# A change to a kernel

A Trainium2 kernel in raw Bass. Each change is traced through the code before it is run; then its result is given, and at the end why.

## The inputs

From the reference program:

~~~python
kernel_name = 'mk_flamingo_gated_d1_seqx_r4_c52ec3'
~~~

The reference program's inputs, by name, type and shape:

~~~text
x: float32 [32, 128, 256]
ctx_1024: float32 [32, 128, 256]
g_xattn: float32 [1]
g_ffn: float32 [1]
L0_xattn_wq_w: float32 [256, 256]
L0_xattn_wq_b: float32 [256]
L0_xattn_wk_w: float32 [256, 256]
L0_xattn_wk_b: float32 [256]
L0_xattn_wv_w: float32 [256, 256]
L0_xattn_wv_b: float32 [256]
L0_xattn_fo_w: float32 [256, 256]
L0_xattn_fo_b: float32 [256]
L0_ffn_weight: float32 [256, 256]
~~~

## The kernel

This version passes the check below. Parts that the changes do not touch are left out, as marked.

~~~python
from contextlib import ExitStack
import concourse.bass as bass
from concourse import mybir
F32 = mybir.dt.float32
F32R = mybir.dt.float32r
ALU = mybir.AluOpType
ACT = mybir.ActivationFunctionType
AX_X = mybir.AxisListType.X
P = 128
HEADS = 16
GROUP = 4
MASKED = -1e30
LN_EPS = 1e-5
TERNARY_EPS = 1e-5
LAG = dict(ln1=0, turn=1, project=5, score=13, value=14, out=20, x1t=21, ffn=21)
CHUNKS = ((0, 1), (2, 3), (4,), (5,))
FIRST = LAG["score"]
AHEAD = 3
C_AHEAD = 2
SLOTS = 26
def gated_block(nc, x, ctx, g_xattn, g_ffn, wq, bq, wk, bk, wv, bv, wo, bo, wf, out, q_dram, k_dram, v_dram,
                attn_dram):
    B, L, D = x.shape
    HD = D // HEADS
    KC = D // P
    NT = B
    NG = NT // GROUP
    N = GROUP * L
    SQ = 4
    R = N // 8
    HV = HD + 1
    assert L == P and D == KC * P and HD == 16 and HEADS == 16 and NT % GROUP == 0 and R == 64
    STEPS = NT + LAG["ffn"]
    OPENED = FIRST - LAG["turn"]
    with ExitStack() as es:
        def sb(name, shape, dt=F32):
            return es.enter_context(nc.sbuf_tensor(name, shape, dt))
        def ps(name):
            return es.enter_context(nc.psum_tensor(name, [P, 512], F32))
        def sem(name):
            return es.enter_context(nc.semaphore(name))
        def sems(name, n):
            return [sem(f"{name}{i}") for i in range(n)]
# ... lines 44 to 46 left out
        xc_t = sb("xc_t", [P, 2, 2, 2 * KC, N], F32R)
# ... lines 48 to 84 left out
        gates_t = sb("gates_t", [P, 2])
        scal = sb("scal", [P, 8])
        p_tr = ps("p_tr")
        p_proj = [ps("p_proj0"), ps("p_proj1")]
        p_score = ps("p_score")
        p_tx = ps("p_tx")
        p_value = ps("p_value")
        p_out = ps("p_out")
        p_ffn = ps("p_ffn")
        p_turn, p_x1t = p_tx[:, 0:256], p_tx[:, 256:512]
        w_loaded = sems("w_loaded", 5)
        bias_loaded = [sem("k_bias_loaded"), sem("v_bias_loaded"), sem("q_bias_loaded")]
        gates_loaded = sem("gates_loaded")
        x_loaded = sems("x_loaded", 8)
        c_loaded = sems("c_loaded", 4)
        y_stored = sems("y_stored", 4)
        nat_written = [sem("k_written"), sem("v_written"), sem("q_written")]
# ... lines 102 to 110 left out
        const_ready = sem("const_ready")
        ones_ready = sem("ones_ready")
        q_bias_scaled = sem("q_bias_scaled")
        is_low_ready = sem("is_low_ready")
# ... lines 115 to 118 left out
        w_hi = sem("w_hi")
        abs_summed = sem("abs_summed")
        abs_total = sem("abs_total")
        setup_chain = sem("setup_chain")
        w_ready = sem("w_ready")
        wf_ready = sem("wf_ready")
# ... lines 125 to 138 left out
        wt_ready = sem("wt_ready")
        wt_meant = sem("wt_meant")
        xn_ready = sem("xn_ready")
        bias_added = sem("bias_added")
        xc_turned = sem("xc_turned")
        xc_hi = sem("xc_hi")
        xc_lo = sem("xc_lo")
        projected = sem("projected")
        nat_ready = sem("nat_ready")
        scored = sem("scored")
        max_done = sem("max_done")
        shift_done = sem("shift_done")
        probs_turned = sem("probs_turned")
# ... lines 152 to 167 left out
        wo_raw = attn_in[:, 0, 1, :].rearrange("p (c d) -> p c d", c=KC)
        w_bank = [p_out, p_ffn, p_value, p_out, p_ffn]
        bo_row = attn
        mean_row = attn_in[:, 1, 0, 0:P]
        ones_f = shifted[:, 0, 0:P]
        q_scale = float(HD) ** -0.5
        KINDS = ((wk_t, 1.0, KC, True), (wv_t, 1.0, KC, False), (wq_t, q_scale, 0, True))
        PAIRS = (("c", 0), ("c", 2), ("x", 0), ("x", 2), ("c", 4), ("c", 6), ("x", 4), ("x", 6))
        def pair_bank(j):
            return p_score if j % 2 else p_tr
        def tr_bank(t):
            return {9: p_tx, 10: p_value}.get(t, p_tr)
        def turns(t):
            return {0: 3, 1: 3, 2: 4, 3: 4, 4: 7, 5: 7, 6: 8, 7: 8}.get(t, t + 1)
        def c_turns(t):
            return {0: 1, 1: 1, 2: 2, 3: 2, 4: 5, 5: 5, 6: 6, 7: 6}.get(t, t + 1)
        def head_minor(w):
            return w.rearrange("p (c i d) -> p c d i", c=KC, i=HEADS)
        def scratch(dram, g):
            if dram is attn_dram:
                return dram[g:g + 1, :, :].rearrange("a p m -> (a p m)")
            n = NT // 2 // NG
            return dram[n * g:n * g + n, :, :, :].rearrange("a m p r -> (a m p r)")
        def chunk_rows(dram, g, c):
            return scratch(dram, g).rearrange("(k c p r) -> c p k r", k=8, c=KC, r=R)[c, :, :, :]
        def class_rows(dram, g, first, n):
            return scratch(dram, g).rearrange("(n f) -> n f", n=P)[first:first + n, :]
        def at(s, stage):
            n = s - LAG[stage]
            return n if 0 <= n < NT else None
        def begun(s, stage):
            return max(0, min(NT, s - LAG[stage] + 1))
        block = es.enter_context(nc.Block())
        @block.sync
        def _(sp):
            def load_x(t):
                if t >= 8:
                    sp.wait_ge(xn_ready, t - 7)
                if t >= SLOTS:
                    sp.wait_ge(y_stored[(t - SLOTS) % 4], 16 * ((t - SLOTS) // 4 + 1))
                sp.dma_start(x_all[:, t % SLOTS, :], x[t, :, :]).then_inc(x_loaded[t % 8], 16)
            def load_c(t):
                if t >= 4:
                    sp.wait_ge(xc_turned, c_turns(t - 4))
                sp.dma_start(c_in[:, t % 4, :], ctx[t, :, :]).then_inc(c_loaded[t % 4], 16)
            def load_weight(i):
                sp.dma_start(w_raw[i], weights[i].rearrange("(c p) d -> p c d", p=P)).then_inc(w_loaded[i], 16)
            def load_bias(i):
                for c in range(KC):
# ... lines 217 to 221 left out
                    sp.dma_start(bias_col[:, KC * i + c:KC * i + c + 1], col,
                                 allow_slow_non_contiguous=True).then_inc(bias_loaded[i], 16)
            def load_gates():
                sp.dma_start(bo_row[:, :], bo.rearrange("(a d) -> a d", a=1).to_broadcast([P, D])
                             ).then_inc(gates_loaded, 16)
                for i, g in enumerate((g_xattn, g_ffn)):
                    sp.dma_start(gates[:, i:i + 1],
                                 g.rearrange("(a d) -> a d", a=1).to_broadcast([P, 1])).then_inc(gates_loaded, 16)
            def read_q(g):
                sp.wait_ge(nat_written[2], 32 * (g + 1))
                if g >= 2:
                    sp.wait_ge(scored, GROUP * (g - 1))
                else:
                    sp.wait_ge(q_zeroed, g + 1)
                for a in range(2):
                    sp.dma_start(q_z[64 * a:64 * a + 64, g % 2, a, :, :].rearrange("p i r -> p (i r)"),
                                 class_rows(q_dram, g, 64 * a, 64)).then_inc(q_stacked[g % 2], 16)
            def read_k(g):
                sp.wait_ge(nat_written[0], 32 * (g + 1))
                if g >= 2:
                    sp.wait_ge(scored, GROUP * (g - 1))
                else:
                    sp.wait_ge(k_zeroed[g], 2)
                for b in range(GROUP):
                    for a in range(2):
                        h = 64 * a + 16 * b
                        sp.dma_start(k_z[h:h + 16, g % 2, b, :, :].rearrange("p i r -> p (i r)"),
                                     class_rows(k_dram, g, h, 16)).then_inc(k_stacked[g % 2], 16)
            def read_v(g):
                sp.wait_ge(nat_written[1], 32 * (g + 1))
                if g >= 2:
                    sp.wait_ge(value_done, GROUP * (g - 1))
                else:
                    sp.wait_ge(v_zeroed[g], 2)
                for b in range(GROUP):
                    sp.dma_start(v_z[32 * b:32 * b + 32, g % 2, b, 0:HD, :].rearrange("p d r -> p (d r)"),
                                 class_rows(v_dram, g, 32 * b, 32)).then_inc(v_stacked[g % 2], 16)
            def write_attn(g):
                sp.wait_ge(attn_turned, GROUP * (g + 1))
                sp.dma_start(attn_dram[g, :, :], attn_t[:, g % 2, :, :].rearrange("p i r -> p (i r)")
                             ).then_inc(attn_written, 16)
# ... lines 263 to 269 left out
            def store(f):
                sp.wait_ge(y_ready, f + 1)
                sp.dma_start(out[f, :, :], x_all[:, f % SLOTS, :]).then_inc(y_stored[f % 4], 16)
            def step(s):
                a = s - LAG["value"]
                if a >= GROUP and a % GROUP == 0 and a // GROUP <= NG:
                    read_attn(a // GROUP - 1)
                if AHEAD <= s + AHEAD < NT:
                    load_x(s + AHEAD)
                if AHEAD <= s + C_AHEAD < NT:
                    load_c(s + C_AHEAD)
                f = at(s - 1, "ffn")
                if f is not None:
                    store(f)
                n = s - LAG["project"]
                if s == FIRST + 2:
                    read_v(1)
                if n >= 2 * GROUP and n % GROUP == 3 and n // GROUP < NG:
                    read_k(n // GROUP)
                if n >= 3 * GROUP and n % GROUP == 0 and n // GROUP <= NG:
                    read_v(n // GROUP - 1)
                    read_q(n // GROUP - 1)
                if 0 <= a < NT and a % GROUP == GROUP - 1:
                    write_attn(a // GROUP)
            load_c(1)
            load_weight(0)
            load_c(3)
            load_x(1)
            load_x(3)
            load_weight(1)
            load_weight(2)
            load_bias(0)
            for t in range(4, 8):
                load_x(t)
            load_c(4)
            load_c(5)
            load_bias(1)
            load_bias(2)
            load_c(6)
            load_c(7)
            load_weight(3)
            load_weight(4)
            load_gates()
            for t in range(8, 12):
                load_x(t)
            read_k(0)
            load_c(8)
            load_c(9)
            load_c(10)
            load_c(11)
            load_x(12)
            read_v(0)
            read_q(0)
            for t in range(13, FIRST + AHEAD):
                load_x(t)
            read_k(1)
            load_c(12)
            load_c(13)
            load_c(14)
            read_q(1)
            for s in range(FIRST, STEPS + 1):
                step(s)
            for i in range(4):
                sp.wait_ge(y_stored[i], 16 * (NT // 4))
        @block.gpsimd
        def _(pool):
# ... lines 336 to 347 left out
            def fill_q(slot):
                pool.memset(q_z[:, slot, :, :, :], 0.0).then_inc(q_zeroed, 1)
            def fill_k(slot, half):
                pool.memset(k_z[:, slot, 2 * half:2 * half + 2, :, :], 0.0).then_inc(k_zeroed[slot], 1)
            def fill_v(slot, half):
                pool.memset(v_z[:, slot, 2 * half:2 * half + 2, :, :], 0.0).then_inc(v_zeroed[slot], 1)
            def order_wo():
                pool.wait_ge(w_loaded[3], 16)
                nc.gpsimd.tensor_copy(wo_raw.rearrange("p c (d i) -> p c d i", i=HEADS),
                                      w_raw[3].rearrange("p c (i d) -> p c d i", i=HEADS)).then_inc(wo_ordered, 1)
            def spreads1(t, n):
                i = t % 8
                pool.wait_ge(mv1_done, t + n)
                nc.gpsimd.tensor_scalar(var1[:, i:i + n], mv1[:, i:i + n, 1], LN_EPS, None, ALU.add
                                        ).then_inc(var1_done, n)
                pool.wait_ge(var1_done, t + n)
                nc.gpsimd.tensor_tensor(rstd1[:, i:i + n], var1[:, i:i + n], neg_half[:, 0:n], ALU.pow
                                        ).then_inc(rstd1_done, n)
                pool.wait_ge(rstd1_done, t + n)
                if n == 1:
                    nc.gpsimd.tensor_scalar(base1[:, i:i + 1], mv1[:, i, 0:1], rstd1[:, i:i + 1], -1.0, ALU.mult,
                                            ALU.mult).then_inc(base1_done, 1)
                else:
                    nc.gpsimd.tensor_tensor(mr1[:, i:i + n], mv1[:, i:i + n, 0], rstd1[:, i:i + n], ALU.mult
                                            ).then_inc(mr1_done, n)
                    pool.wait_ge(mr1_done, t + n)
                    nc.gpsimd.tensor_scalar(base1[:, i:i + n], mr1[:, i:i + n], -1.0, None, ALU.mult
                                            ).then_inc(base1_done, n)
            def normal1(t):
                i = t % 8
                pool.wait_ge(x_loaded[t % 8], 16 * (t // 8 + 1))
                if t >= 4:
                    pool.wait_ge(xc_turned, turns(t - 4))
                pool.wait_ge(base1_done, t + 1)
                nc.gpsimd.tensor_scalar(xn[:, t % 4, :], x_all[:, t % SLOTS, :], rstd1[:, i:i + 1], base1[:, i:i + 1],
                                        ALU.mult, ALU.add).then_inc(xn_ready, 1)
            def gains2(o):
                i = o % 2
# ... lines 386 to 390 left out
                if o == 0:
                    pool.wait_ge(setup_chain, 4)
                if o >= 2:
                    pool.wait_ge(y_ready, o - 1)
# ... lines 395 to 397 left out
            def add_bias(o):
                if o == 0:
                    pool.wait_ge(bo_ready, 1)
                pool.wait_ge(xn_ready, o + 1)
                nc.gpsimd.tensor_tensor(x_all[:, o % SLOTS, :], x_all[:, o % SLOTS, :], bo_gated[:, :], ALU.add
                                        ).then_inc(bias_added, 1)
            def step(s):
                t = at(s, "ln1")
                if t is not None:
                    spreads1(t, 1)
                    normal1(t)
                o = at(s, "out")
                if o is not None:
                    gains2(o)
                o = s + 5 - LAG["out"]
                if 0 <= o < NT:
                    add_bias(o)
                if FIRST <= s < FIRST + 2:
                    fill_v(1, s - FIRST)
            fill_k(0, 0)
            fill_k(0, 1)
            fill_q(0)
            fill_q(1)
            spreads1(0, 4)
            for t in range(4):
                normal1(t)
            fill_k(1, 0)
            order_wo()
            spreads1(4, 4)
            for t in range(4, 8):
                normal1(t)
            fill_k(1, 1)
            spreads1(8, 4)
            for t in range(8, 12):
                normal1(t)
            spreads1(12, 1)
            normal1(12)
            for s in range(FIRST, STEPS):
                step(s)
        @block.scalar
        def _(act):
            def load_c(t):
                act.dma_start(c_in[:, t, :], ctx[t, :, :]).then_inc(c_loaded[t], 16)
            def load_x(t):
                act.dma_start(x_all[:, t, :], x[t, :, :]).then_inc(x_loaded[t], 16)
            def weight_hi(i):
                w, scale, _, minor = KINDS[i]
                act.wait_ge(w_transposed, i + 1)
                src = w_bank[i][:, :]
                to = w[:, 0, :, :].rearrange("p c d -> p (c d)")
                if minor:
                    src = head_minor(src)
                    to = to.rearrange("p (c d i) -> p c d i", c=KC, i=HEADS)
                act.activation(to, src, ACT.Copy, scale=scale).then_inc(w_hi, 1)
            def weights_of():
                act.wait_ge(w_transposed, 4)
                act.activation(wo_t[:, :], w_bank[3][:, :], ACT.Copy).then_inc(w_hi, 1)
                act.wait_ge(w_loaded[4], 16)
                act.activation(wt[:, :],
                               w_raw[4].rearrange("p c d -> p (c d)"), ACT.Abs,
                               accum_out=scal[:, 0:1]).then_inc(abs_summed, 1)
            def gates_of():
                act.wait_ge(gates_loaded, 48)
                act.activation(gates_t[:, :], gates[:, :], ACT.Tanh).then_inc(gates_tanh, 1)
                act.wait_ge(gates_tanh, 1)
                act.activation(bo_gated[:, :], bo_row[:, :], ACT.Copy, scale=gates_t[:, 0:1]).then_inc(bo_ready, 1)
            def write_chunk(g, c):
                act.wait_ge(nat_ready, 6 * g + c + 1)
                act.dma_start(chunk_rows((k_dram, v_dram, q_dram)[c // KC], g, c % KC),
                              nat[:, c, :].rearrange("p (k r) -> p k r", r=R)).then_inc(nat_written[c // KC], 16)
            def keep_chunk(g, c):
                i = 6 * g + c
                act.wait_ge(projected, i + 1)
                if g == 0:
                    if c // KC < 2:
                        act.wait_ge(bias_loaded[c // KC], 16 * KC)
                    else:
                        act.wait_ge(q_bias_scaled, 1)
                if g > 0:
                    act.wait_ge(nat_written[c // KC], 32 * g)
                src, to = p_proj[i % 2][:, :], nat[:, c, :]
                if KINDS[c // KC][3]:
                    src = src.rearrange("p (q h y) -> p h q y", q=SQ, h=8)
                    to = to.rearrange("p (h q y) -> p h q y", q=SQ, h=8)
                else:
                    src = src.rearrange("p (w h y) -> p h w y", w=8, h=8)
                    to = to.rearrange("p (h w y) -> p h w y", w=8, h=8)
                act.activation(to, src, ACT.Identity, bias=bias_col[:, c:c + 1]).then_inc(nat_ready, 1)
                write_chunk(g, c)
            def pair_hi(j):
                what, t = PAIRS[j]
                b = 0 if what == "x" else KC
                act.wait_ge(xc_turned, j + 1)
                to = xc_t[:, t // GROUP, 0, b:b + KC, t % GROUP * L:t % GROUP * L + 2 * L]
                act.activation(to.rearrange("p k (t l) -> p k t l", t=2),
                               pair_bank(j)[:, :].rearrange("p (t k l) -> p k t l", t=2, k=KC), ACT.Copy
                               ).then_inc(xc_hi, 1)
            def tile_hi(t):
                g, o = t // GROUP, t % GROUP * L
                act.wait_ge(xc_turned, t + 1)
                if g >= 2:
                    act.wait_ge(projected, 6 * (g - 1))
                act.activation(xc_t[:, g % 2, 0, :, o:o + L], tr_bank(t)[:, :].rearrange("p (b l) -> p b l", b=2 * KC),
                               ACT.Copy).then_inc(xc_hi, 1)
            def step(s):
                o = at(s, "x1t")
                if o is not None:
                    act.wait_ge(x1_turned, o + 1)
                    if o >= 2:
                        act.wait_ge(ffn_done, o - 1)
                    act.activation(x1_t[:, o % 2, 0, :], p_x1t, ACT.Copy).then_inc(x1_hi, 1)
                t = at(s, "turn")
                if t is not None:
                    tile_hi(t)
                n = at(s, "project")
                chunks = () if n is None else CHUNKS[n % GROUP]
                e = at(s, "score")
                if e is not None:
                    act.wait_ge(probs_turned, e + 1)
                    if e == 0:
                        act.wait_ge(masks_ready, 2)
                    if e >= 2:
                        act.wait_ge(value_done, e - 1)
                    for half in range(2):
                        act.activation(probs_t[:, e % 2, :, half, :],
                                       p_turn.rearrange("p (k i) -> p k i", i=HEADS), ACT.Exp,
                                       bias=half_bias[:, half:half + 1]).then_inc(exp_done, 1)
                for c in chunks:
                    keep_chunk(n // GROUP, c)
            for t in (0, 2):
                load_c(t)
            for t in (0, 2):
                load_x(t)
            act.wait_ge(ones_ready, 1)
            act.activation(scal[:, 7:8], ones_f[:, 0:1], ACT.Copy).then_inc(warmed, 1)
            pair_hi(0)
            weight_hi(0)
            pair_hi(1)
            weight_hi(1)
            keep_chunk(0, 0)
            keep_chunk(0, 1)
            weight_hi(2)
            pair_hi(2)
            pair_hi(3)
            keep_chunk(0, 2)
            keep_chunk(0, 3)
            pair_hi(4)
            keep_chunk(0, 4)
            pair_hi(5)
            keep_chunk(0, 5)
            keep_chunk(1, 0)
            pair_hi(6)
            keep_chunk(1, 1)
            pair_hi(7)
            keep_chunk(1, 2)
            weights_of()
            keep_chunk(1, 3)
            tile_hi(8)
            keep_chunk(1, 4)
            tile_hi(9)
            keep_chunk(1, 5)
            tile_hi(10)
            tile_hi(11)
            gates_of()
            for s in range(FIRST, STEPS):
                step(s)
        @block.vector
        def _(dve):
            def fill_v(slot, half):
                dve.memset(v_z[:, slot, 2 * half:2 * half + 2, :, :], 0.0).then_inc(v_zeroed[slot], 1)
            def ones_v(slot):
                dve.wait_ge(v_zeroed[slot], 2)
                for b in range(GROUP):
                    dve.memset(v_z[32 * b:32 * b + 32, slot, b, HD, :], 1.0).then_inc(v_ones[slot], 1)
            def weight_lo(i):
                w, scale, _, minor = KINDS[i]
                dve.wait_ge(w_hi, i + 1)
                for kc in range(KC):
                    src = w_bank[i][:, kc * D:kc * D + D]
                    hi, lo = w[:, 0, kc, :], w[:, 1, kc, :]
                    if minor:
                        src = src.rearrange("p (i d) -> p d i", i=HEADS)
                        hi, lo = (v.rearrange("p (d i) -> p d i", i=HEADS) for v in (hi, lo))
                    dve.scalar_tensor_tensor(out=lo, in0=src, scalar=scale, in1=hi.bitcast(F32),
                                             op0=ALU.mult, op1=ALU.subtract).then_inc(w_ready, 1)
            def scale_q_bias():
                dve.wait_ge(bias_loaded[2], 16 * KC)
                dve.tensor_scalar(bias_col[:, 2 * KC:3 * KC], bias_col[:, 2 * KC:3 * KC], q_scale, None, ALU.mult
                                  ).then_inc(q_bias_scaled, 1)
            def masks():
                dve.wait_ge(const_ready, 6)
                dve.tensor_reduce(is_low[:, :], in_class[:, :].rearrange("p (b s) -> p s b", s=2)[:, 1:2, :], AX_X,
                                  ALU.add).then_inc(is_low_ready, 1)
                dve.wait_ge(is_low_ready, 1)
                dve.tensor_scalar(half_bias[:, 0:1], is_low[:, :], MASKED, None, ALU.mult).then_inc(masks_ready, 1)
                dve.tensor_scalar(half_bias[:, 1:2], is_low[:, :], -1.0, -MASKED, ALU.add, ALU.mult
                                  ).then_inc(masks_ready, 1)
            def ternary(part):
                above, below = x1_t[:, 0, :, :], x1_t[:, 1, :, :]
                above, below = (v.rearrange("p x d -> p (x d)") for v in (above, below))
                if part == 0:
                    dve.wait_ge(gates_tanh, 1)
                    dve.wait_ge(abs_total, 1)
                    dve.tensor_scalar(scal[:, 1:2], p_out[:, 0:1], 1.0 / (D * D), TERNARY_EPS, ALU.mult, ALU.max
                                      ).then_inc(setup_chain, 1)
                    dve.wait_ge(setup_chain, 1)
                    dve.tensor_scalar(scal[:, 2:3], scal[:, 1:2], 0.5, None, ALU.mult).then_inc(setup_chain, 1)
                    dve.tensor_scalar(scal[:, 3:4], scal[:, 1:2], -0.5, None, ALU.mult).then_inc(setup_chain, 1)
                    dve.tensor_tensor(scal[:, 4:5], scal[:, 1:2], gates_t[:, 1:2], ALU.mult).then_inc(setup_chain, 1)
                elif part == 1:
                    dve.wait_ge(setup_chain, 4)
                    dve.wait_ge(w_transposed, 5)
                    dve.tensor_scalar(above, w_bank[4][:, :], scal[:, 2:3], None, ALU.is_gt).then_inc(setup_chain, 1)
                elif part == 2:
                    dve.tensor_scalar(below, w_bank[4][:, :], scal[:, 3:4], None, ALU.is_lt).then_inc(setup_chain, 1)
                elif part == 3:
                    dve.wait_ge(setup_chain, 6)
                    dve.tensor_tensor(wt[:, :], above.bitcast(F32), below.bitcast(F32), ALU.subtract).then_inc(wt_ready, 1)
                else:
                    dve.wait_ge(wt_meant, 1)
                    dve.tensor_tensor(wf_t[:, :].rearrange("p (c d) -> p c d", c=KC),
                                      wt[:, :].rearrange("p (c d) -> p c d", c=KC),
                                      p_ffn[:, 0:D].rearrange("p (a d) -> p a d", a=1).to_broadcast([P, KC, D]),
                                      ALU.subtract).then_inc(wf_ready, 1)
            def statistics1(t, n):
                for u in range(t, t + n):
                    dve.wait_ge(x_loaded[u % 8], 16 * (u // 8 + 1))
                    if u >= 8:
                        dve.wait_ge(mv1_done, u - 7)
                    dve.bn_stats(stats1[:, u % 8, :], x_all[:, u % SLOTS, :]).then_inc(stats1_done, 1)
                dve.wait_ge(stats1_done, t + n)
                for u in range(t, t + n):
                    if u >= 8:
                        dve.wait_ge(xn_ready, u - 7)
                    dve.bn_aggr(mv1[:, u % 8, :], stats1[:, u % 8, :]).then_inc(mv1_done, 1)
            def pair_lo(j):
                what, t = PAIRS[j]
                b = 0 if what == "x" else KC
                dve.wait_ge(xc_hi, j + 1)
                part = [xc_t[:, t // GROUP, i, b:b + KC, t % GROUP * L:t % GROUP * L + 2 * L].rearrange(
                    "p k (t l) -> p k t l", t=2) for i in range(2)]
                dve.tensor_tensor(part[1], pair_bank(j)[:, :].rearrange("p (t k l) -> p k t l", t=2, k=KC),
                                  part[0].bitcast(F32), ALU.subtract).then_inc(xc_lo, 1)
            def tile_lo(t):
                g, o = t // GROUP, t % GROUP * L
                dve.wait_ge(xc_hi, t + 1)
                dve.tensor_tensor(xc_t[:, g % 2, 1, :, o:o + L], tr_bank(t)[:, :].rearrange("p (b l) -> p b l", b=2 * KC),
                                  xc_t[:, g % 2, 0, :, o:o + L].bitcast(F32), ALU.subtract).then_inc(xc_lo, 1)
            def step(s):
                f = at(s - 1, "ffn")
                if f is not None:
                    dve.wait_ge(ffn_done, f + 1)
                    dve.wait_ge(gain2_done, f + 1)
                    dve.scalar_tensor_tensor(out=x_all[:, f % SLOTS, :], in0=p_ffn[:, 0:D],
                                             scalar=gain2[:, f % 2:f % 2 + 1],
                                             in1=x_all[:, f % SLOTS, :], op0=ALU.mult, op1=ALU.add).then_inc(y_ready, 1)
                t = at(s, "ln1")
                if t is not None:
                    statistics1(t, 1)
                e = at(s, "score")
                if e is not None:
                    scores = p_score[:, 0:256].rearrange("p (k j) -> p k j", j=HEADS)
                    dve.wait_ge(scored, e + 1)
                    dve.tensor_reduce(row_max[:, :], scores, AX_X, ALU.max).then_inc(max_done, 1)
                    dve.wait_ge(max_done, e + 1)
                    if e >= 2:
# ... lines 664 to 668 left out
                if v is not None:
# ... lines 670 to 674 left out
                    dve.tensor_tensor(attn[:, :].rearrange("p (k d) -> p k d", d=HD), out3[:, :, 0:HD],
                                      recip[:, :].rearrange("p (k a) -> p k a", a=1).to_broadcast([P, 16, HD]),
                                      ALU.mult).then_inc(attn_kept, 1)
                o = at(s, "x1t")
                if o is not None:
# ... lines 680 to 692 left out
                if t is not None:
                    tile_lo(t)
                o = at(s, "out")
                if o is not None:
                    dve.wait_ge(out_done, o + 1)
                    dve.wait_ge(bias_added, o + 1)
                    dve.scalar_tensor_tensor(out=x_all[:, o % SLOTS, :], in0=p_out[:, 0:D], scalar=gates_t[:, 0:1],
                                             in1=x_all[:, o % SLOTS, :], op0=ALU.mult, op1=ALU.add).then_inc(x1_ready, 1)
                    dve.wait_ge(x1_ready, o + 1)
                    if o >= 2:
# ... lines 703 to 705 left out
                    dve.bn_aggr(mv2[:, o % 2, :], stats2[:, o % 2, :]).then_inc(mv2_done, 1)
                if s == FIRST + 2:
                    ones_v(1)
                if FIRST < s <= FIRST + 5:
                    ternary(s - FIRST - 1)
            dve.memset(ones_f[:, :], 1.0).then_inc(ones_ready, 1)
            fill_v(0, 0)
            fill_v(0, 1)
            pair_lo(0)
            weight_lo(0)
            pair_lo(1)
            statistics1(0, 4)
            weight_lo(1)
            statistics1(4, 4)
            weight_lo(2)
            scale_q_bias()
            pair_lo(2)
            pair_lo(3)
            masks()
            ones_v(0)
            pair_lo(4)
            pair_lo(5)
            statistics1(8, 4)
            pair_lo(6)
            pair_lo(7)
            statistics1(OPENED, 1)
            for t in range(8, OPENED):
                tile_lo(t)
            for s in range(FIRST, STEPS + 1):
                step(s)
        @block.tensor
        def _(pe):
            def turn_weight(i):
                pe.wait_ge(w_loaded[i], 16)
                if i == 3:
                    pe.wait_ge(wo_ordered, 1)
                w = wo_raw if i == 3 else w_raw[i]
                for kc in range(KC):
                    for oc in range(KC):
                        o = kc * D + oc * P
                        last = pe.transpose(w_bank[i][:, o:o + P], w[:, oc, kc * P:kc * P + P], ident[:, :])
                last.then_inc(w_transposed, 1)
            def scores(e):
                g, u = e // GROUP, e % GROUP
                if u == 0:
                    pe.wait_ge(q_stacked[g % 2], 16 * 2 * (g // 2 + 1))
                    pe.wait_ge(k_stacked[g % 2], 16 * 8 * (g // 2 + 1))
                if e == 0:
                    pe.wait_ge(xc_lo, len(PAIRS))
                else:
                    pe.wait_ge(shift_done, e)
                cols = p_score[:, 0:256].rearrange("p (z b s j) -> p z s b j", z=2, b=GROUP, s=2)
                for s2 in range(2):
                    for sl in range(2):
                        for sq in range(SQ):
                            r = 16 * sq + 8 * sl + 4 * s2 + u
                            last = pe.matmul(cols[32 * sq:32 * sq + 32, s2, sl, :, :],
                                             q_z[:, g % 2, :, :, :].rearrange("p a i r -> p (a i) r")[:, :, r],
                                             k_z[:, g % 2, :, :, :].rearrange("p b i r -> p (b i) r")[:, :, r],
                                             start=True, stop=True)
                last.then_inc(scored, 1)
            def turn_probs(s, e):
                pe.wait_ge(shift_done, e + 1)
                if e >= 1:
                    pe.wait_ge(exp_done, 2 * e)
                else:
                    pe.wait_ge(xc_lo, 10)
                if begun(s, "x1t") > 0:
                    pe.wait_ge(x1_lo, begun(s, "x1t"))
                for s2 in range(2):
                    last = pe.transpose(p_turn[:, P * s2:P * s2 + P], shifted[:, e % 2, P * s2:P * s2 + P], ident[:, :])
                last.then_inc(probs_turned, 1)
            def values(v):
# ... lines 779 to 784 left out
                if v >= 1:
                    pe.wait_ge(attn_kept, v)
                else:
                    pe.wait_ge(xc_lo, 11)
                cells = p_value[:, 0:16 * HV].rearrange("p (z b a d) -> p z a b d", z=2, b=GROUP, a=2)
                for s2 in range(2):
                    for a in range(2):
                        for sq in range(SQ):
                            r = 16 * sq + 8 * a + 4 * s2 + u
                            last = pe.matmul(cells[32 * sq:32 * sq + 32, s2, a, :, :],
                                             probs_t[:, v % 2, 8 * s2 + 2 * sq + a, :, :].rearrange("p x i -> p (x i)"),
                                             v_z[:, g % 2, :, :, :].rearrange("p b d r -> p (b d) r")[:, :, r],
                                             start=True, stop=True)
                last.then_inc(value_done, 1)
            PARTS = ((0, 0), (0, 1), (1, 0))
            def project(g, c):
                i = 6 * g + c
                if g == 0 and c % KC == 0:
                    pe.wait_ge(w_ready, c + KC)
                if g >= 2:
                    if c == 0:
                        pe.wait_ge(xc_lo, GROUP * (g + 1))
                elif c % KC == 0:
                    pe.wait_ge(xc_lo, (c_turns if c < 2 * KC else turns)(GROUP * g + 3))
                if i >= 2:
                    pe.wait_ge(nat_ready, i - 1)
                w, _, src, _ = KINDS[c // KC]
                o = c % KC * P
                for kc in range(KC):
                    for ws, ms in PARTS:
                        last = pe.matmul(p_proj[i % 2][:, :], w[:, ws, kc, o:o + P], xc_t[:, g % 2, ms, src + kc, :],
                                         start=(kc == 0 and (ws, ms) == PARTS[0]),
                                         stop=(kc == KC - 1 and (ws, ms) == PARTS[-1]))
                last.then_inc(projected, 1)
            def turn_pair(j):
                what, t = PAIRS[j]
                if j == 0:
                    pe.wait_ge(const_ready, 4)
                if j >= 2:
                    pe.wait_ge(xc_lo, j - 1)
                for u in range(t, t + 2):
                    if what == "x":
                        pe.wait_ge(xn_ready, u + 1)
                        src = xn[:, u % 4, :]
                    else:
                        pe.wait_ge(c_loaded[u % 4], 16 * (u // 4 + 1))
                        src = c_in[:, u % 4, :]
                    for kc in range(KC):
                        o = (u - t) * KC * L + kc * L
                        last = pe.transpose(pair_bank(j)[:, o:o + L], src[:, kc * P:kc * P + P], ident[:, :])
                last.then_inc(xc_turned, 1)
            def turn_tile(t):
                pe.wait_ge(xn_ready, t + 1)
                pe.wait_ge(c_loaded[t % 4], 16 * (t // 4 + 1))
                if t == 10:
                    pe.wait_ge(w_ready, 3 * KC)
                elif t != 9:
                    pe.wait_ge(xc_lo, {8: 7, 11: 9}.get(t, t))
                for i in range(2 * KC):
                    src = xn[:, t % 4, i * P:i * P + P] if i < KC else c_in[:, t % 4, (i - KC) * P:(i - KC) * P + P]
                    last = pe.transpose(tr_bank(t)[:, i * L:(i + 1) * L], src, ident[:, :])
                last.then_inc(xc_turned, 1)
            def mean_weights():
                pe.wait_ge(mean_ready, 1)
                pe.wait_ge(wt_ready, 1)
                for kc in range(KC):
                    last = pe.matmul(p_ffn[:, 0:D], mean_row[:, :], wt[:, kc * D:(kc + 1) * D], start=(kc == 0),
                                     stop=(kc == KC - 1))
                last.then_inc(wt_meant, 1)
            def sum_abs():
                pe.wait_ge(abs_summed, 1)
                pe.wait_ge(ones_ready, 1)
                pe.wait_ge(w_hi, 4)
                pe.matmul(p_out[:, 0:1], ones_f[:, :], scal[:, 0:1], start=True, stop=True).then_inc(abs_total, 1)
            def step(s):
                e = at(s, "score")
                if e is not None:
                    scores(e)
                v = at(s, "value")
                if v is not None:
                    values(v)
                o = at(s, "x1t")
                if o is not None:
                    pe.wait_ge(x1_ready, o + 1)
                    if o >= 1:
                        pe.wait_ge(x1_lo, o)
                    if begun(s - 1, "score") > 0:
                        pe.wait_ge(exp_done, 2 * begun(s - 1, "score"))
                    for kc in range(KC):
                        last = pe.transpose(p_x1t[:, kc * L:(kc + 1) * L], x_all[:, o % SLOTS, kc * P:kc * P + P], ident[:, :])
                    last.then_inc(x1_turned, 1)
                t = at(s, "turn")
                if t is not None:
                    turn_tile(t)
                o = at(s, "out")
                if o is not None:
                    g, q = o // GROUP, o % GROUP
                    if q == 0:
                        pe.wait_ge(attn_loaded[g % 2], 16 * KC * (g // 2 + 1))
                    if o >= 1:
                        pe.wait_ge(x1_ready, o)
                    else:
                        pe.wait_ge(wf_ready, 1)
                    for kc in range(KC):
                        last = pe.matmul(p_out[:, 0:D], attn_in[:, g % 2, kc, q * P:q * P + P],
                                         wo_t[:, kc * D:(kc + 1) * D], start=(kc == 0), stop=(kc == KC - 1))
                    last.then_inc(out_done, 1)
                n = at(s, "project")
                chunks = () if n is None else CHUNKS[n % GROUP]
                for c in chunks[:1]:
                    project(n // GROUP, c)
                if e is not None:
                    turn_probs(s, e)
                for c in chunks[1:]:
                    project(n // GROUP, c)
                f = at(s, "ffn")
                if f is not None:
                    pe.wait_ge(x1_lo, f + 1)
                    if f >= 1:
                        pe.wait_ge(y_ready, f)
                    for kc in range(KC):
                        for part in range(2):
                            last = pe.matmul(p_ffn[:, 0:D], x1_t[:, f % 2, part, kc * L:(kc + 1) * L],
                                             wf_t[:, kc * D:(kc + 1) * D], start=(kc + part == 0),
                                             stop=(kc == KC - 1 and part == 1))
                    last.then_inc(ffn_done, 1)
                if s == FIRST + 4:
                    mean_weights()
            turn_pair(0)
            turn_weight(0)
            turn_pair(1)
            project(0, 0)
            turn_weight(1)
            project(0, 1)
            turn_weight(2)
            project(0, 2)
            turn_pair(2)
            turn_pair(3)
            project(0, 3)
            turn_pair(4)
            project(0, 4)
            turn_pair(5)
            project(0, 5)
            project(1, 0)
            turn_pair(6)
            project(1, 1)
            turn_pair(7)
            project(1, 2)
            pe.wait_ge(w_ready, KC)
            turn_weight(3)
            pe.wait_ge(w_ready, 2 * KC)
            turn_weight(4)
            project(1, 3)
            turn_tile(8)
            project(1, 4)
            turn_tile(9)
            project(1, 5)
            turn_tile(10)
            sum_abs()
            turn_tile(11)
            for s in range(FIRST, STEPS):
                step(s)
_INS = ["x", "ctx_1024", "g_xattn", "g_ffn", "L0_xattn_wq_w", "L0_xattn_wq_b", "L0_xattn_wk_w", "L0_xattn_wk_b",
        "L0_xattn_wv_w", "L0_xattn_wv_b", "L0_xattn_fo_w", "L0_xattn_fo_b", "L0_ffn_weight"]
def kernel(**inputs):
    import concourse.bacc as _bacc
# ... lines 951 to 954 left out
    for name in _INS:
        a = _np.ascontiguousarray(inputs[name])
        arrays[f"in_{name}"] = a
        args.append(nc.dram_tensor(f"in_{name}", a.shape, mybir.dt.from_np(a.dtype), kind="ExternalInput").ap())
    args.append(nc.dram_tensor("out_x", inputs["x"].shape, F32, kind="ExternalOutput").ap())
    batches, tokens, dim = inputs["x"].shape
    for name, shape in (("q", (batches // 2, 4 * dim // P, P, tokens // 2)),
# ... lines 962 to 964 left out
        args.append(nc.dram_tensor(f"scratch_{name}", shape, F32, kind="Internal").ap())
# ... lines 966 to 969 left out
~~~

## The check

Each version is built for the chip and then run in the instruction-level simulator with its race detector on. The run must end, and the outputs must be finite and agree with the reference within bounds. A version can fail by a data race, a semaphore race, a deadlock, NaN or inf, wrong values, a read of memory that it has not written, or a refusal by the build. The simulator fills memory that was never written with NaN and refuses most reads of bytes that still belong to an earlier tile.

## Change 1, to the kernel above

~~~diff
--- before.py
+++ after.py
@@ -92,6 +92,7 @@
         p_out = ps("p_out")
         p_ffn = ps("p_ffn")
         p_turn, p_x1t = p_tx[:, 0:256], p_tx[:, 256:512]
+        p_abs = p_score[:, 256:257]
         w_loaded = sems("w_loaded", 5)
         bias_loaded = [sem("k_bias_loaded"), sem("v_bias_loaded"), sem("q_bias_loaded")]
         gates_loaded = sem("gates_loaded")
@@ -172,15 +173,18 @@
         ones_f = shifted[:, 0, 0:P]
         q_scale = float(HD) ** -0.5
         KINDS = ((wk_t, 1.0, KC, True), (wv_t, 1.0, KC, False), (wq_t, q_scale, 0, True))
-        PAIRS = (("c", 0), ("c", 2), ("x", 0), ("x", 2), ("c", 4), ("c", 6), ("x", 4), ("x", 6))
+        PAIRS = (("c", 0), ("c", 2), ("c", 4), ("c", 6), ("x", 0), ("x", 2), ("x", 4), ("x", 6))
+        PLACES = ((0, 0), (0, 1), (0, 2), (0, 3), (1, 0), (1, 1), (0, 4), (0, 5), (1, 2), (1, 3), (1, 4), (1, 5))
+        def place(g, c):
+            return PLACES.index((g, c)) if g < 2 else 6 * g + c
         def pair_bank(j):
-            return p_score if j % 2 else p_tr
+            return (p_tr, p_score, p_tx)[j % 3]
         def tr_bank(t):
-            return {9: p_tx, 10: p_value}.get(t, p_tr)
+            return {8: p_tx, 10: p_value, 11: p_out}.get(t, p_tr)
         def turns(t):
-            return {0: 3, 1: 3, 2: 4, 3: 4, 4: 7, 5: 7, 6: 8, 7: 8}.get(t, t + 1)
+            return 5 + t // 2 if t < 8 else t + 1
         def c_turns(t):
-            return {0: 1, 1: 1, 2: 2, 3: 2, 4: 5, 5: 5, 6: 6, 7: 6}.get(t, t + 1)
+            return 1 + t // 2 if t < 8 else t + 1
         def head_minor(w):
             return w.rearrange("p (c i d) -> p c d i", c=KC, i=HEADS)
         def scratch(dram, g):
@@ -312,19 +316,18 @@
             load_gates()
             for t in range(8, 12):
                 load_x(t)
+            for t in range(8, 12):
+                load_c(t)
             read_k(0)
-            load_c(8)
-            load_c(9)
-            load_c(10)
-            load_c(11)
             load_x(12)
             read_v(0)
+            load_x(13)
+            load_x(14)
             read_q(0)
-            for t in range(13, FIRST + AHEAD):
-                load_x(t)
+            load_c(12)
+            load_x(15)
+            load_c(13)
             read_k(1)
-            load_c(12)
-            load_c(13)
             load_c(14)
             read_q(1)
             for s in range(FIRST, STEPS + 1):
@@ -421,15 +424,15 @@
             spreads1(0, 4)
             for t in range(4):
                 normal1(t)
-            fill_k(1, 0)
-            order_wo()
             spreads1(4, 4)
             for t in range(4, 8):
                 normal1(t)
-            fill_k(1, 1)
+            order_wo()
             spreads1(8, 4)
             for t in range(8, 12):
                 normal1(t)
+            fill_k(1, 0)
+            fill_k(1, 1)
             spreads1(12, 1)
             normal1(12)
             for s in range(FIRST, STEPS):
@@ -462,11 +465,11 @@
                 act.wait_ge(gates_tanh, 1)
                 act.activation(bo_gated[:, :], bo_row[:, :], ACT.Copy, scale=gates_t[:, 0:1]).then_inc(bo_ready, 1)
             def write_chunk(g, c):
-                act.wait_ge(nat_ready, 6 * g + c + 1)
+                act.wait_ge(nat_ready, place(g, c) + 1)
                 act.dma_start(chunk_rows((k_dram, v_dram, q_dram)[c // KC], g, c % KC),
                               nat[:, c, :].rearrange("p (k r) -> p k r", r=R)).then_inc(nat_written[c // KC], 16)
             def keep_chunk(g, c):
-                i = 6 * g + c
+                i = place(g, c)
                 act.wait_ge(projected, i + 1)
                 if g == 0:
                     if c // KC < 2:
@@ -537,28 +540,24 @@
             keep_chunk(0, 0)
             keep_chunk(0, 1)
             weight_hi(2)
+            keep_chunk(0, 2)
             pair_hi(2)
+            keep_chunk(0, 3)
             pair_hi(3)
-            keep_chunk(0, 2)
-            keep_chunk(0, 3)
             pair_hi(4)
+            pair_hi(5)
+            keep_chunk(1, 0)
+            keep_chunk(1, 1)
             keep_chunk(0, 4)
-            pair_hi(5)
             keep_chunk(0, 5)
-            keep_chunk(1, 0)
             pair_hi(6)
-            keep_chunk(1, 1)
             pair_hi(7)
             keep_chunk(1, 2)
             weights_of()
             keep_chunk(1, 3)
-            tile_hi(8)
+            gates_of()
             keep_chunk(1, 4)
-            tile_hi(9)
             keep_chunk(1, 5)
-            tile_hi(10)
-            tile_hi(11)
-            gates_of()
             for s in range(FIRST, STEPS):
                 step(s)
         @block.vector
@@ -598,7 +597,7 @@
                 if part == 0:
                     dve.wait_ge(gates_tanh, 1)
                     dve.wait_ge(abs_total, 1)
-                    dve.tensor_scalar(scal[:, 1:2], p_out[:, 0:1], 1.0 / (D * D), TERNARY_EPS, ALU.mult, ALU.max
+                    dve.tensor_scalar(scal[:, 1:2], p_abs, 1.0 / (D * D), TERNARY_EPS, ALU.mult, ALU.max
                                       ).then_inc(setup_chain, 1)
                     dve.wait_ge(setup_chain, 1)
                     dve.tensor_scalar(scal[:, 2:3], scal[:, 1:2], 0.5, None, ALU.mult).then_inc(setup_chain, 1)
@@ -638,6 +637,13 @@
                     "p k (t l) -> p k t l", t=2) for i in range(2)]
                 dve.tensor_tensor(part[1], pair_bank(j)[:, :].rearrange("p (t k l) -> p k t l", t=2, k=KC),
                                   part[0].bitcast(F32), ALU.subtract).then_inc(xc_lo, 1)
+            def tile_parts(t):
+                g, o = t // GROUP, t % GROUP * L
+                dve.wait_ge(xc_turned, t + 1)
+                dve.wait_ge(projected, place(0, 5) + 1)
+                dve.tensor_copy(xc_t[:, g % 2, 0, :, o:o + L], tr_bank(t)[:, :].rearrange("p (b l) -> p b l", b=2 * KC)
+                                ).then_inc(xc_hi, 1)
+                tile_lo(t)
             def tile_lo(t):
                 g, o = t // GROUP, t % GROUP * L
                 dve.wait_ge(xc_hi, t + 1)
@@ -710,7 +716,6 @@
                     ternary(s - FIRST - 1)
             dve.memset(ones_f[:, :], 1.0).then_inc(ones_ready, 1)
             fill_v(0, 0)
-            fill_v(0, 1)
             pair_lo(0)
             weight_lo(0)
             pair_lo(1)
@@ -720,17 +725,18 @@
             weight_lo(2)
             scale_q_bias()
             pair_lo(2)
+            masks()
             pair_lo(3)
-            masks()
-            ones_v(0)
             pair_lo(4)
             pair_lo(5)
+            fill_v(0, 1)
+            ones_v(0)
             statistics1(8, 4)
             pair_lo(6)
             pair_lo(7)
             statistics1(OPENED, 1)
             for t in range(8, OPENED):
-                tile_lo(t)
+                tile_parts(t)
             for s in range(FIRST, STEPS + 1):
                 step(s)
         @block.tensor
@@ -769,7 +775,7 @@
                 if e >= 1:
                     pe.wait_ge(exp_done, 2 * e)
                 else:
-                    pe.wait_ge(xc_lo, 10)
+                    pe.wait_ge(xc_lo, 9)
                 if begun(s, "x1t") > 0:
                     pe.wait_ge(x1_lo, begun(s, "x1t"))
                 for s2 in range(2):
@@ -797,8 +803,12 @@
                                              start=True, stop=True)
                 last.then_inc(value_done, 1)
             PARTS = ((0, 0), (0, 1), (1, 0))
+            def warm(n):
+                pe.wait_ge(ones_ready, 1)
+                for _ in range(n):
+                    pe.matmul(p_proj[1][:, 0:P], ones_f[:, :], ones_f[:, :], start=True, stop=True)
             def project(g, c):
-                i = 6 * g + c
+                i = place(g, c)
                 if g == 0 and c % KC == 0:
                     pe.wait_ge(w_ready, c + KC)
                 if g >= 2:
@@ -820,8 +830,8 @@
                 what, t = PAIRS[j]
                 if j == 0:
                     pe.wait_ge(const_ready, 4)
-                if j >= 2:
-                    pe.wait_ge(xc_lo, j - 1)
+                if j >= 3:
+                    pe.wait_ge(xc_lo, j - 2)
                 for u in range(t, t + 2):
                     if what == "x":
                         pe.wait_ge(xn_ready, u + 1)
@@ -838,8 +848,10 @@
                 pe.wait_ge(c_loaded[t % 4], 16 * (t // 4 + 1))
                 if t == 10:
                     pe.wait_ge(w_ready, 3 * KC)
-                elif t != 9:
-                    pe.wait_ge(xc_lo, {8: 7, 11: 9}.get(t, t))
+                elif t == 11:
+                    pe.wait_ge(w_hi, 4)
+                else:
+                    pe.wait_ge(xc_lo, {8: 6, 9: 7, OPENED: 10}.get(t, t))
                 for i in range(2 * KC):
                     src = xn[:, t % 4, i * P:i * P + P] if i < KC else c_in[:, t % 4, (i - KC) * P:(i - KC) * P + P]
                     last = pe.transpose(tr_bank(t)[:, i * L:(i + 1) * L], src, ident[:, :])
@@ -854,8 +866,8 @@
             def sum_abs():
                 pe.wait_ge(abs_summed, 1)
                 pe.wait_ge(ones_ready, 1)
-                pe.wait_ge(w_hi, 4)
-                pe.matmul(p_out[:, 0:1], ones_f[:, :], scal[:, 0:1], start=True, stop=True).then_inc(abs_total, 1)
+                pe.wait_ge(xc_lo, len(PAIRS))
+                pe.matmul(p_abs, ones_f[:, :], scal[:, 0:1], start=True, stop=True).then_inc(abs_total, 1)
             def step(s):
                 e = at(s, "score")
                 if e is not None:
@@ -910,24 +922,27 @@
                     last.then_inc(ffn_done, 1)
                 if s == FIRST + 4:
                     mean_weights()
+            warm(6)
             turn_pair(0)
+            warm(1)
             turn_weight(0)
             turn_pair(1)
+            warm(4)
             project(0, 0)
             turn_weight(1)
             project(0, 1)
             turn_weight(2)
             project(0, 2)
             turn_pair(2)
+            project(0, 3)
             turn_pair(3)
-            project(0, 3)
             turn_pair(4)
+            turn_pair(5)
+            project(1, 0)
+            project(1, 1)
             project(0, 4)
-            turn_pair(5)
             project(0, 5)
-            project(1, 0)
             turn_pair(6)
-            project(1, 1)
             turn_pair(7)
             project(1, 2)
             pe.wait_ge(w_ready, KC)
@@ -936,11 +951,11 @@
             turn_weight(4)
             project(1, 3)
             turn_tile(8)
+            turn_tile(9)
             project(1, 4)
-            turn_tile(9)
-            project(1, 5)
             turn_tile(10)
             sum_abs()
+            project(1, 5)
             turn_tile(11)
             for s in range(FIRST, STEPS):
                 step(s)
~~~

### Trace

1. Hunks in order.
- `p_abs = p_score[:, 256:257]`: new name in the p_score bank.
- `PAIRS` reordered to c0, c2, c4, c6, x0, x2, x4, x6. `PLACES`/`place` are new. `pair_bank` rotates p_tr, p_score, p_tx. `tr_bank` puts tile 8 in p_tx, 10 in p_value, 11 in p_out, the rest in p_tr. `turns` and `c_turns` are redone.
- Sync: c8 to c11 before `read_k(0)`, with x13 to x15 and c12, c13 interleaved.
- Pool: `order_wo` and the `fill_k(1, ..)` calls move.
- Scalar: `place` numbers the chunks, the prologue is reordered, `tile_hi(8..11)` is removed and `gates_of` comes earlier.
- Vector: `p_abs` is read in ternary part 0, `tile_parts` is new, `fill_v(0, 1)`, `ones_v(0)` and `masks` move.
- Tensor: `warm`, `place`, new xc_lo constants, `sum_abs` into p_abs, reordered prologue.

2. Constants: FIRST = 13, OPENED = 12, KC = 2. Do the pair counts match? x tile t < 8 is in pair 4 + t//2, so its count is 5 + t//2. c tiles give 1 + t//2. Both agree with `turns` and `c_turns`. `turn_pair(j)` reuses the bank of pair j-3, which needs xc_lo j-2, and `pe.wait_ge(xc_lo, j - 2)` is exactly that.

3. Chunk numbers. PE order is 00, 01, 02, 03, 10, 11, 04, 05, 12, 13, 14, 15, the same as `PLACES`. Scalar keeps them in the same order. Place i uses p_proj[i%2] after nat_ready i-1. Group 2 starts at 12. For nat_written, `keep_chunk(1, 0)` waits 32 on the k semaphore before issuing another k DMA, so `read_k(0)` at 32 cannot be met by a group 1 store. The same holds for v and q.

4. Does project read finished data? (0,0) needs c0..3: c_turns(3) = 2. (0,4) needs x0..3: turns(3) = 6. (1,0) needs c4..7: 4. (1,4) needs x4..7: 8. All are right.

5. Deadlock in the prologue? `load_c(8..11)` wait xc_turned 3, 3, 4, 4, met by c pairs needing only c4..c7. `load_x(12)` needs xn_ready 5, and normal1(4) needs xc_turned 5, which is turn_pair(4) on x0, x1. `read_v(0)` needs fill_v(0,1), after pair_lo(5), which needs only x2, x3. `read_q(0)` needs (0,5), after turn_pair(5). `load_c(12)` needs turn_tile(8), which needs xn_ready 9; normal1(8) needs turn 7, pair 6 on x4, x5. `load_c(13)` and `load_c(14)` need turns 10 and 11. `read_k(1)` needs the fills after normal1(11), which needs turn 8. No cycle appears.

6. Bank reuse.
- Tile 8 in p_tx waits xc_lo 6 (pair 5). Tile 9 in p_tr waits 7 (pair 6).
- Tile 10 in p_value waits w_ready 6 (weight 2). Tile 11 in p_out waits w_hi 4, weight 3 copied out; weight 0's readers were closed by `pe.wait_ge(w_ready, KC)`.
- Tile 12 in p_tr waits xc_lo 10, tile_lo(9). turn_probs(0) writes p_tx after xc_lo 9. values(0) waits 11. p_out's next writer is at "out", long after project(2,0) waited xc_lo 12. All closed.

7. `warm`: ones_f is written by Vector before ones_ready. It writes p_proj[1], which PE later overwrites with start=True. The Trainium skill's TensorE page says matmuls start and complete in program order, so this WAW holds. Nothing reads the warm result.

8. `tile_parts` overwrites xc_t slot 0 with tiles 8..11. Group 0 readers end at (0,5), place 7, and the wait is projected 8. The copy is PSUM to SBUF on Vector, legal. tile_lo waits xc_hi t+1 for the copy's landing.

9. Who else increments xc_hi? Scalar's pair_hi makes 1..8. Vector's copies for 8..11 make 9..12. Scalar's `tile_hi(12)`, at s = 13, adds another. Is that last one ordered after Vector's increments? Its waits: `act.wait_ge(xc_turned, t + 1)` = 13 and `act.wait_ge(projected, 6 * (g - 1))` = 12. xc_turned 13 comes from turn_tile(12), whose waits are xn_ready 13, c_loaded[0] 64 and xc_lo 10.
 xc_lo 10 means tile_lo(9) finished and says nothing of Vector's copies of tiles 10 and 11.
 xn_ready 13 rests on statistics1(12), which precedes tile_parts, and on turn 9. c12 rests on turn 9. projected 12 rests on PE and nat_ready.

10. Could another wait carry the order? PE before turn_tile(12): scores(0) waits q_stacked, k_stacked and xc_lo 8; turn_tile(11) waits w_hi 4; sum_abs waits xc_lo 8. project(2,0), which waits xc_lo 12, is issued after turn_tile(12). Scalar before tile_hi(12): keep_chunk(1,5) and gates_of, neither waiting for xc_lo. No edge is found. So after tile_lo(9), xc_hi is 10; Vector issues copy(10) and waits xc_hi 11. Scalar's increment for tile 12 can supply the 11. tile_lo(10) may then read xc_t before its copy lands; the Trainium skill says Vector's DRAIN does not make a same-engine read-after-write safe. Tile 11's wait for 12 has the same flaw. Formerly Scalar made every xc_hi increment in queue order, so this hazard is new.

11. p_abs. sum_abs writes col 256 after xc_lo 8, so pair 7's reader is done. scores writes cols 0:256 with start=True, which clears bits, not data, so the value survives. Is Vector's read ordered with later scores? Ternary part 0 is at the end of s = 14. PE's scores(2) at s = 15 waits `shift_done` 2, made by Vector earlier in s = 14. Between them PE has `values(0)`, turn_tile(13), projects and turn_probs(1), none of which waits for ternary 0. So a PE write and Vector read of one bank are unordered, and the skill calls an overlap in the same bank and quadrant a PSUM collision. PE has a long project in between, so an actual overlap is possible rather than sure.

12. gates_of moved earlier: gates_loaded needs only the Sync loads, issued without dependence on later turns. masks and ones_v(0) keep their waits. Body lines of read_attn, values and gains2 are left out and are not judged.

13. Ranking. First met is the xc_hi race around tiles 10 to 12: a wait for 11 or 12 that either Vector's or Scalar's increment can meet, present in the dependency graph on every schedule. The p_score bank conflict comes later, at s = 14 to 15. The forecast is a semaphore race.

Verdict before the run: it fails with a semaphore race (chance of passing: 14 in 100).

### Result

The version failed with a semaphore race.

~~~text
SemaphoreRace: Activation (I-1137) increments semaphore 177:xc_hi from 12 to 13 and is not ordered after DVE (I-1705)'s wait for it >= 11, which can be met by DVE (I-1703) (incremented it to 11) and also by this update: on hardware the wait may pass after either.
~~~

## Trying a fix

Steps 9 and 10 found it: Activation I-1137 is `tile_hi(12)`, DVE I-1705 `tile_lo(10)`'s wait, I-1703 its copy. Ordering that Activation increment after xc_lo 12 covers tiles 10 and 11. Step 11's unordered p_abs read gets its own wait before `scores(2)`.

~~~diff
--- before.py
+++ after.py
@@ -501,4 +501,6 @@
                 if g >= 2:
                     act.wait_ge(projected, 6 * (g - 1))
+                if t == OPENED:
+                    act.wait_ge(xc_lo, t)
                 act.activation(xc_t[:, g % 2, 0, :, o:o + L], tr_bank(t)[:, :].rearrange("p (b l) -> p b l", b=2 * KC),
                                ACT.Copy).then_inc(xc_hi, 1)
@@ -761,4 +763,6 @@
                 else:
                     pe.wait_ge(shift_done, e)
+                if e == 2:
+                    pe.wait_ge(setup_chain, 1)
                 cols = p_score[:, 0:256].rearrange("p (z b s j) -> p z s b j", z=2, b=GROUP, s=2)
                 for s2 in range(2):
~~~

xc_lo reaches 12 only after Vector's waits for xc_hi 11 and 12, so Scalar's tile 12 increment can meet neither. `tile_parts(11)` needs no Scalar work from step 13, so no cycle forms. The setup_chain wait comes from s = 14 and is needed at s = 15, again without a cycle; its later increments follow the first. The remaining risk is an aliased buffer in left-out lines that the moved loads or fills touch. Chance of passing: 82 in 100.

The patched version passed the check.

The run confirms that the patched version passes; it was not run on a chip. The `xc_lo` wait cures the reported race and keeps Vector's copies, but gives up any overlap of Scalar's tile 12 copy with Vector's work on tiles 10 and 11. Raising `turn_tile(12)`'s wait from 10 to 12 was another place. The `setup_chain` wait holds back `scores(2)`; no run tested it alone, so its need is not proven.

## Why change 1 failed

The message turns on this rule: an increment that could meet a wait that does not count it must be ordered after that wait, or after the increments that the wait counted. In the original kernel the `xc_hi` increments were all Scalar's, in tile order on one queue, so this order came with the queue.

A chip could be harmed: the early wait lets `tile_lo(10)` read the high part before `tensor_copy` lands, and the Trainium skill's Vector page says that the DRAIN does not make a same-engine read-after-write safe. Wrong values on a chip are possible; that was not run.

The trace in hindsight. The forecast was right. Steps 9 and 10 decided it, and the message bears them out. The recount agrees: xc_turned 13, projected 12, c_loaded[0] 64, and place 7 for chunk (0, 5).

Step 11's second fault, the `p_abs` read in `ternary(0)` unordered with `scores(2)`, is not settled by the message, which reports the first race alone. The printed waits support it. The patched version orders the pair as well, but its pass does not show that the check would have refused them. Step 12 set aside the partly omitted `values`, `gains2` and `read_attn`; the finding does not rest on them.

To carry over. When part of a counted sequence moves to another engine but keeps its semaphore, trace whether each increment that another engine makes is ordered after every wait that it could meet and that does not count it, or after the increments which that wait counts. A bank-reuse wait such as xc_lo 10 may prove only an earlier tile.
